# A change to a kernel

A Trainium2 kernel in raw Bass. Each change is traced through the code before it is run; then its result is given, and at the end why.

## The inputs

From the reference program:

~~~python
kernel_name = 'mk_conv_preact_d2_conv_nchw256_4965d5'
~~~

The reference program's inputs, by name, type and shape:

~~~text
x: float32 [8, 256, 56, 56]
L0_conv_dw_off_w: float32 [256, 1, 7, 7]
L0_conv_dw_off_b: float32 [256]
L0_conv_pw_off_w: float32 [18, 256, 1, 1]
L0_conv_pw_off_b: float32 [18]
L0_conv_dw_msk_w: float32 [256, 1, 7, 7]
L0_conv_dw_msk_b: float32 [256]
L0_conv_pw_msk_w: float32 [9, 256, 1, 1]
L0_conv_pw_msk_b: float32 [9]
L0_conv_weight: float32 [256, 256, 3, 3]
L0_conv_bias: float32 [256]
L1_conv_conv_w: float32 [256, 1024]
L1_conv_gamma: float32 [256]
L1_conv_beta: float32 [256]
~~~

## The kernel

This version passes the check below. Parts that the changes do not touch are left out, as marked.

~~~python
from contextlib import ExitStack
# ... lines 2 to 7 stand in the diff
ACT = mybir.ActivationFunctionType
B, C, H, W = 8, 256, 56, 56
P = 128
CH = C // P
HW = H * W
ROWS = 8
NG = H // ROWS
GP = ROWS * W
TROWS = 2
NT = ROWS // TROWS
TP = TROWS * W
K = 9
# ... lines 20 to 31 stand in the diff
SPLIT = 5 * NT
UH = H // 2
# ... lines 34 to 48 stand in the diff
    with ExitStack() as ctx:
        def sb(name, shape, dt=F32):
            return ctx.enter_context(nc.sbuf_tensor(name, shape, dt))
# ... lines 52 to 58 stand in the diff
        bias_s = sb("bias_s", [P, CH])
        gamma_s = sb("gamma_s", [P, CH])
        beta_s = sb("beta_s", [P, CH])
        ident = sb("ident", [P, P])
        sel = sb("sel", [P, NO])
# ... lines 64 to 72 stand in the diff
        clamped = sb("clamped", [TP, NT, 2 * K])
        cell_i = sb("cell_i", [TP, NT, 2 * K], I32)
# ... lines 75 to 87 left out
        slots_all = sb("slots", [P, SLOTS, 4, C])
        slots = slots_all[0:TP]
        comb = sb("comb", [TP, SBUFS, C])
# ... lines 91 to 99 stand in the diff
        ybuf = sb("ybuf", [P, 2, GP])
        st_y = sb("st_y", [P, CH, B * NG, 6])
        bn = sb("bn", [P, CH, 8])
        banks = [ctx.enter_context(nc.psum_tensor(f"bank{i}", [P, 512], F32)) for i in range(8)]
# ... lines 104 to 118 stand in the diff
        z_ready = sem("z_ready")
        z_copied = sem("z_copied")
        off_ready = sem("off_ready")
        front_dve = sem("front_dve")
        idx_ready = sem("idx_ready")
        idx_staged = sem("idx_staged")
        slot_claimed = sem("slot_claimed")
        sp_passed, dve_passed, pe_passed = sem("sp_passed"), sem("dve_passed"), sem("pe_passed")
# ... lines 127 to 131 left out
        combined = sem("combined")
        comb_read = sem("comb_read")
        samp_ready = sem("samp_ready")
        samp_copied = sem("samp_copied")
# ... lines 136 to 142 stand in the diff
        x1_normed = sem("x1_normed")
        x1_extended = sem("x1_extended")
        y_mm = sem("y_mm")
        y_chain = sem("y_chain")
        y_ready = sem("y_ready")
        rows_free = sem("rows_free")
        ybuf_free = sem("ybuf_free")
# ... lines 150 to 167 stand in the diff
            return n // NT, n % NT
# ... lines 169 to 186 stand in the diff
            last_front()
            second_image(B - 2)
# ... lines 189 to 196 left out
        def _(sp):
# ... lines 198 to 213 left out
            ):
                sp.dma_start(dst, src).then_inc(loaded, 16)
# ... lines 216 to 238 stand in the diff
                        sp.sem_inc(sp_passed, 1)
# ... lines 240 to 257 stand in the diff
                    sp.dma_start(x1_v[bass.ds(bb, 1), :, :, bass.ds(j * GP, GP)]
# ... lines 259 to 301 stand in the diff
                    return
                g = bb * NG + j
                ring = g % RING
                pool.wait_ge(idx_ready, g + 1 + PRIMED)
                def stage_indices(buf, n_staged):
                    nc.gpsimd.tensor_copy(buf[:].rearrange("p t k -> p (t k)"),
                                          idx_ring[:, bass.ds(ring, 1), :].rearrange("p a n -> p (a n)"))\
# ... lines 309 to 315 stand in the diff
                        stage_indices(idx_b, 2)
                    buf = idx_a if n < SPLIT else idx_b
                    pool.wait_ge(combined, after_combined(g, n - SLOTS))
                    pool.sem_inc(slot_claimed, 1)
                    pool.indirect_dma_start(
                        slots[:, n % SLOTS, :, :].rearrange("p s c -> p (s c)"), None,
                        tables[bp].rearrange("e s c -> e (s c)"),
                        bass.IndirectOffsetOnAxis(ap=buf[:, t, k:k + 1], axis=0),
                    ).then_inc(gathered[n % SLOTS], 16)
# ... lines 325 to 339 stand in the diff
            dve.sem_inc(combined, SLOTS)
            dve.wait_ge(setup_dve, 1)
            dve.wait_ge(loaded, N_LOADS * 16)
            for c in range(CH):
                for kx in range(KS):
                    for f, lo, hi in ((0, 0, 2 * K), (1, 2 * K, NO)):
                        n = hi - lo
                        taps = dw_tmp[:, f, c, :].rearrange("p (y x) -> p y x", x=KS)[:, :, kx:kx + 1]
# ... lines 348 to 355 stand in the diff
                                                   dwb_s[:, f, c:c + 1], None, ALU.add)
            last.then_inc(setup_dve, 1)
            src = [l1_tmp[:, i * CH * C:(i + 1) * CH * C].rearrange("p (m o) -> p m o", m=CH) for i in range(3)]
            sums = l1_tmp[:, 3 * CH * C:5 * CH * C].rearrange("p (a m o) -> p a m o", a=2, m=CH)
            scale = 0.5 / 16
# ... lines 361 to 368 left out
            for i, s in ((1, scale), (2, scale), (3, scale), (4, -scale)):
                last = nc.vector.tensor_scalar(w_l1[:, :, i, :], w_l1[:, :, i, :], s, None, ALU.mult)
            last.then_inc(setup_dve, 1)
            dve.wait_ge(setup_pe, 1)
            nc.vector.tensor_tensor(bias_row, off_ps[0:TP, 0:NO], pwb_tmp, ALU.add).then_inc(setup_dve, 1)
            dve.wait_ge(setup_dve, 6)
# ... lines 375 to 380 stand in the diff
                dve.sem_inc(dve_passed, 1)
                nc.vector.bn_aggr(q[:, 0:2], stats).then_inc(s["dve"], 1)
                dve.wait_ge(s["dve"], n * 5 + 1)
                nc.vector.scalar_tensor_tensor(q[:, 1:2], q[:, 0:1], q[:, 0:1], q[:, 1:2],
                                               ALU.mult, ALU.add).then_inc(s["dve"], 1)
                dve.wait_ge(s["pe"], n + 1)
                nc.vector.tensor_copy(q[:, 2:4], stat_ps[kind]).then_inc(s["dve"], 1)
                dve.wait_ge(s["dve"], n * 5 + 3)
                nc.vector.scalar_tensor_tensor(q[:, 6:7], q[:, 2:3], q[:, 2:3], q[:, 3:4],
                                               ALU.mult, ALU.subtract).then_inc(s["dve"], 1)
                dve.wait_ge(s["std"], n + 1)
                nc.vector.reciprocal(q[:, 4:5], q[:, 7:8]).then_inc(s["dve"], 1)
# ... lines 393 to 410 stand in the diff
                def after(i):
                    dve.wait_ge(front_dve, first + i)
                dve.wait_ge(off_ready, f + 1 + PRIMED)
                nc.vector.tensor_tensor(pos[:], off_ps[0:TP, 0:NT * NO].rearrange("p (t o) -> p t o", o=NO),
                                        base[:, bass.ds(j * NT, NT), :], ALU.add).then_inc(front_dve, 1)
# ... lines 416 to 427 left out
                nc.vector.tensor_tensor(frac[:], clamped[:], cell[:], ALU.subtract).then_inc(front_dve, 1)
                nc.vector.scalar_tensor_tensor(row_f[:], cell[:, :, 0:K], float(TS), cell[:, :, K:2 * K],
                                               ALU.mult, ALU.add).then_inc(front_dve, 1)
                after(8)
                nc.vector.tensor_scalar(frac0[:], frac[:], -1.0, 1.0, ALU.mult, ALU.add).then_inc(front_dve, 1)
# ... lines 433 to 439 stand in the diff
                nc.vector.tensor_tensor(my[:, 0], frac0[:, :, 0:K], pos[:, :, 2 * K:NO], ALU.mult)\
                    .then_inc(front_dve, 1)
                after(11)
                for cy in range(2):
                    for cx in range(2):
                        dst = wt_ring[:, bass.ds(ring, 1), 2 * cy + cx, :].rearrange("p a (t k) -> p (a t) k", t=NT)
                        last = nc.vector.tensor_tensor(dst, my[:, cy], (frac if cx else frac0)[:, :, K:2 * K],
# ... lines 447 to 468 left out
            def last_front():
                indices_and_weights(B * NG - 1, NG - 1)
            def step(fb, bb, lb, j, fp, bp, last=False):
# ... lines 472 to 477 stand in the diff
                            second_layer(lb, j, m)
                    return
# ... lines 480 to 485 stand in the diff
                        second_layer(lb, j, Y_AT.index(k - 1))
                if not last:
                    first_tap(g + 1)
                dve.wait_ge(tap_done, g * K + K + PRIMED)
                dve.wait_ge(xres_loaded, g * 16 + 16)
# ... lines 491 to 498 left out
            def second_layer(lb, j, m):
                done = lb * (CH * NG * 3) + j * (CH * 3) + 3 * m
# ... lines 501 to 503 left out
                for odd in range(2):
                    ins = nc.vector.scalar_tensor_tensor(
# ... lines 506 to 540 left out
            for m in range(CH):
                dve.wait_ge(bn_std, 4 * CH)
                nc.vector.tensor_tensor(bn[:, m, 5:6], bn[:, m, 0:1], bn[:, m, 4:5], ALU.mult).then_inc(bn_std, 1)
            for m in range(CH):
                dve.wait_ge(bn_std, 5 * CH)
# ... lines 546 to 556 stand in the diff
            def std(kind, n):
                s, q = norm[kind], nrm[kind]
# ... lines 559 to 574 stand in the diff
                    act.wait_ge(gathered[n % SLOTS], g * (GATHERS // SLOTS * 16) + 16 * (n // SLOTS + 1))
                    act.wait_ge(comb_read, g * GATHERS + (n + 1))
                    nc.scalar.mul(comb[:, n % SBUFS, :], slots[:, n % SLOTS, 0, :], wts0[:, t, k:k + 1])\
                        .then_inc(product, 1)
            def first_tap(g):
# ... lines 580 to 585 left out
                act.wait_ge(wts0_staged, g + 1)
# ... lines 587 to 604 stand in the diff
                    for i in range(ZS):
                        part = slice(32 * i, 32 * i + 32)
# ... lines 607 to 609 left out
                def copy_u():
                    act.wait_ge(u_ready, lb * (NG + 1) + (j + 2))
                    half_rows(bass.ds(j * UR + (1 + UR), UR))
                if lb is not None:
# ... lines 614 to 629 stand in the diff
                            act.wait_ge(samp_ready, g * K + (k + 1))
                        else:
                            act.wait_ge(comb_read, g * GATHERS + (SBUFS + NT * (k + 1)))
                        act.wait_ge(tap_done, g * K + k + PRIMED)
                        nc.scalar.copy(samp[:, c, :], samp_ps[c][:, 0:GP]).then_inc(samp_copied, 1)
                for k in range(K):
                    if k + 1 < K:
# ... lines 637 to 649 stand in the diff
                    nc.scalar.activation(x1img[:, m, cols], x1img[:, m, cols], ACT.Identity,
                                         bias=nrm[f"m{m}"][:, 5:6], scale=nrm[f"m{m}"][:, 4:5])\
                        .then_inc(x1_normed, 1)
# ... lines 653 to 657 left out
            def second_image(b):
# ... lines 659 to 668 left out
                act.wait_ge(y_ready, b * (CH * NG) + PRIMED)
                act.wait_ge(u_ready, b * (NG + 1) + 1)
# ... lines 671 to 677 stand in the diff
            act.wait_ge(bn_std, CH)
            for m in range(CH):
                nc.scalar.activation(bn[:, m, 2:3], bn[:, m, 1:2], ACT.Sqrt, bias=eps_s[:, 0:1], scale=1.0)\
# ... lines 681 to 690 stand in the diff
            pe.wait_ge(loaded, N_LOADS * 16)
            pe.wait_ge(setup_dve, 2)
            for f, lo, hi in ((0, 0, 2 * K), (1, 2 * K, NO)):
                for c in range(CH):
                    last = nc.tensor.matmul(off_ps[0:TP, lo:hi], dwb_wide[:, f, c, :], pw_s[:, c, lo:hi],
# ... lines 696 to 698 left out
            for primed in (rows_turned, off_ready, z_ready, tap_done):
                pe.sem_inc(primed, PRIMED)
            pe.wait_ge(setup_dve, SETUP_DVE)
            def stat(kind, n):
                s = norm[kind]
# ... lines 704 to 736 stand in the diff
                    for t in range(NT):
                        ins = nc.tensor.matmul(off_ps[0:TP, t * NO:(t + 1) * NO],
                                               z_s[:, t * TP:(t + 1) * TP], sel[:], start=True, stop=True)
                    ins.then_inc(off_ready, 1)
# ... lines 741 to 750 stand in the diff
                    if m == 0:
                        pe.wait_ge(y_ready, lb * (CH * NG) + j * CH + PRIMED)
                    else:
                        pe.wait_ge(y_ready, lb * (CH * NG) + j * CH + 1 + PRIMED)
                    for c in range(CH):
                        ins = nc.tensor.matmul(y_ps[:, 0:GP], w_l1[:, c, 0, m * P:(m + 1) * P],
# ... lines 757 to 769 left out
                def turn_samples(k):
                    for c in range(CH):
                        pe.wait_ge(samp_copied, g * (2 * K) + 2 * k + PRIMED)
                        for t in range(NT):
                            n = k * NT + t
                            pe.wait_ge(combined, after_combined(g, n))
                            ins = nc.tensor.transpose(samp_ps[c][:, t * TP:(t + 1) * TP],
# ... lines 777 to 781 left out
                def tap(k):
# ... lines 783 to 785 left out
                    for m in range(CH):
                        for c in range(CH):
                            ins = nc.tensor.matmul(out_ps[m][:, 0:GP], w_def[:, c, k, m * P:(m + 1) * P],
                                                   samp[:, c, :], start=(k == 0 and c == 0),
                                                   stop=(k == K - 1 and c == CH - 1))
                    ins.then_inc(tap_done, 1)
                for k in range(K):
# ... lines 793 to 807 stand in the diff
                    pe.wait_ge(u_copied, b * (4 * (NG + 1) + 1) + PRIMED)
                else:
                    pe.wait_ge(u_copied, b * (4 * (NG + 1) + 1) + piece * 4 + 1 + PRIMED)
                for m in range(CH):
                    for i in range(4 * CH):
                        q, c = i // CH, i % CH
                        pix = x1img[:, c, cols].rearrange("p (r a w d) -> p a d r w", a=2, d=2, w=UH)
                        ins = nc.tensor.matmul(off_ps[:, UCOL + m * UR * UH:UCOL + (m + 1) * UR * UH],
# ... lines 816 to 823 left out
def kernel(**inputs):
# ... lines 825 to 827 left out
    a = {k: np.asarray(v) for k, v in inputs.items()}
# ... lines 829 to 835 stand in the diff
        "dw": np.stack([a["L0_conv_dw_off_w"].reshape(C, KS * KS), a["L0_conv_dw_msk_w"].reshape(C, KS * KS)])
            .reshape(2, CH, P, KS * KS).transpose(2, 0, 1, 3),
# ... lines 838 to 864 left out
~~~

## The check

Each version is built for the chip and then run in the instruction-level simulator with its race detector on. The run must end, and the outputs must be finite and agree with the reference within bounds. A version can fail by a data race, a semaphore race, a deadlock, NaN or inf, wrong values, a read of memory that it has not written, or a refusal by the build. The simulator fills memory that was never written with NaN and refuses most reads of bytes that still belong to an earlier tile.

## Change 1, to the kernel above

~~~diff
--- before.py
+++ after.py
@@ -2,6 +2,7 @@
 import concourse.bass as bass
 from concourse import mybir
 F32 = mybir.dt.float32
+F32R = mybir.dt.float32r
 I32 = mybir.dt.int32
 U32 = mybir.dt.uint32
 ALU = mybir.AluOpType
@@ -20,12 +21,18 @@
 NO = 3 * K
 KS = 7
 PAD = KS // 2
-WP = W + 2 * PAD
 ZS = 4
-ZX = W + ZS - 1
+ZX = W + ZS
 ZW = ROWS * ZX
-TS = H + 2
-TE = -(-TS * TS // TP) * TP
+ABOVE = ROWS - PAD
+NP = (ABOVE + H + PAD) // ROWS
+WR = ROWS + 2 * PAD
+WC = W + 2 * PAD + 2
+TS = W + 2
+TR = NP * ROWS + 1
+TE = TR * TS
+WRITTEN = NP * 64
+ZEROS = 6
 GATHERS = K * NT
 SLOTS = 9
 SBUFS = 6
@@ -34,15 +41,16 @@
 UR = ROWS // 2
 UP = UH + 2
 UCOL = 128
-Y_AT = (4, 5)
+U_AT = 0
+Z_AT = K - KS
+Y_AT = (1, 3)
 RING = NG + 1
 EPS = 1e-5
 PRIMED = 1
-def build(nc, x, pw, pwb, dw, dwb, wdef, bias, wl1, gamma, beta, ident_in, sel_in, gavg_in, grid_in, out):
+def build(nc, x, xp, pw, pwb, dw, dwb, wdef, bias, wl1, gamma, beta, ident_in, sel_in, gavg_in, grid_in, out):
     tables = [nc.dram_tensor(f"table{i}", (TE, 4, C), F32, kind="Internal").ap() for i in range(2)]
     x1_d = nc.dram_tensor("x1_d", (B, C, HW), F32, kind="Internal").ap()
     y_d = nc.dram_tensor("y_d", (B, C, HW), F32, kind="Internal").ap()
-    x_v = x.rearrange("b (m p) h w -> b p m (h w)", p=P)
     x1_v = x1_d.rearrange("b (m p) n -> b p m n", p=P)
     y_v = y_d.rearrange("b (m p) n -> b p m n", p=P)
     out_v = out.rearrange("b (m p) h w -> b p m (h w)", p=P)
@@ -52,7 +60,8 @@
         def sem(name):
             return ctx.enter_context(nc.semaphore(name))
         w_def = sb("w_def", [P, CH, K, C])
-        w_z = sb("w_z", [P, CH, KS, 2, P])
+        w_zh = sb("w_zh", [P, CH, KS, 2, P], F32R)
+        w_zl = sb("w_zl", [P, CH, KS, 2, P], F32R)
         w_l1 = sb("w_l1", [P, CH, 5, C])
         pw_s = sb("pw_s", [P, CH, NO])
         dwb_s = sb("dwb_s", [P, 2, CH])
@@ -64,9 +73,14 @@
         gavg = sb("gavg", [P, P])
         base = sb("base", [TP, NG * NT, NO])
         eps_s = sb("eps_s", [P, 1])
-        raw = sb("raw", [P, HW])
-        xpad = sb("xpad", [P, CH, WP, ZX + ZS])
-        stage = sb("stage", [P, CH, ROWS, W])
+        raw = sb("raw", [P, CH, ROWS, W])
+        ahead = sb("ahead", [P, CH, GP])
+        keep = sb("keep", [P, NG])
+        edge_b = sb("edge_b", [P, CH, NG])
+        low_b = sb("low_b", [P, CH])
+        xn = sb("xn", [P, CH, ROWS, W])
+        win_h = sb("win_h", [P, CH, WR, WC], F32R)
+        win_l = sb("win_l", [P, CH, WR, WC], F32R)
         rows_t = sb("rows_t", [W, ROWS, C])
         z_s = sb("z_s", [P, GP])
         pos = sb("pos", [TP, NT, NO])
@@ -91,9 +105,10 @@
         samp = sb("samp", [P, CH, GP])
         xres = sb("xres", [P, CH, GP])
         x1img = sb("x1img", [P, CH, HW + GP])
-        st_n = sb("st_n", [P, NG, 6])
+        NORMS = ("n0", "n1", "m0", "m1")
+        st_n = sb("st_n", [P, CH, NG, 6])
         st_m = sb("st_m", [P, CH, NG, 6])
-        nrm = {k: sb(f"nrm_{k}", [P, 8]) for k in ("n", "m0", "m1")}
+        nrm = {k: sb(f"nrm_{k}", [P, 8]) for k in NORMS}
         upad = sb("upad", [P, CH, 1 + UR * (NG + 1), UP])
         vert = sb("vert", [P, ROWS, UP])
         resized = sb("resized", [P, ROWS, W])
@@ -104,15 +119,23 @@
         z_ps, out_ps, samp_ps, y_ps = banks[0], banks[2:4], banks[4:6], banks[1]
         off_ps, rows_ps = banks[6], banks[7]
         u_ps = off_ps[:, UCOL:UCOL + CH * UR * UH].rearrange("p (m r w) -> p m r w", m=CH, w=UH)
-        stat_ps = {"n": off_ps[:, 496:498], "m0": off_ps[:, 500:502], "m1": off_ps[:, 504:506]}
+        stat_ps = {k: off_ps[:, 496 + 4 * i:498 + 4 * i] for i, k in enumerate(NORMS)}
         loaded = sem("loaded")
         setup_dve = sem("setup_dve")
         setup_pe = sem("setup_pe")
         zero_src = sem("zero_src")
         zeroed = sem("zeroed")
         raw_loaded = sem("raw_loaded")
-        norm = {k: {s: sem(f"{k}_{s}") for s in ("dve", "pe", "std", "ready", "done")} for k in ("n", "m0", "m1")}
-        staged = sem("staged")
+        norm = {k: {s: sem(f"{k}_{s}") for s in ("dve", "pe", "std", "ready")} for k in NORMS}
+        edges_ready = sem("edges_ready")
+        img0_loaded = sem("img0_loaded")
+        ahead_loaded = sem("ahead_loaded")
+        ahead_read = sem("ahead_read")
+        shifted = sem("shifted")
+        low_ready = sem("low_ready")
+        xn_ready = sem("xn_ready")
+        high_ready = sem("high_ready")
+        rest_ready = sem("rest_ready")
         rows_turned = sem("rows_turned")
         rows_copied = sem("rows_copied")
         table_written = [sem(f"table_written{i}") for i in range(2)]
@@ -136,7 +159,6 @@
         tap_done = sem("tap_done")
         xres_loaded = sem("xres_loaded")
         x1_ready = sem("x1_ready")
-        x1_stats = sem("x1_stats")
         x1_stored = sem("x1_stored")
         u_ready = sem("u_ready")
         u_copied = sem("u_copied")
@@ -150,18 +172,26 @@
         y_stored = [sem(f"y_stored{i}") for i in range(2)]
         bn_chain = sem("bn_chain")
         bn_std = sem("bn_std")
-        in_y = [sem(f"in_y{m}") for m in range(CH)]
-        in_x1 = [sem(f"in_x1{m}") for m in range(CH)]
+        in_y = [sem(f"in_y{i}") for i in range(4)]
+        in_x1 = [sem(f"in_x1{i}") for i in range(4)]
         relu_done = sem("relu_done")
         sum_done = sem("sum_done")
-        out_stored = [sem(f"out_stored{m}") for m in range(CH)]
+        out_stored = [sem(f"out_stored{i}") for i in range(4)]
+        QP = HW // 2
+        def y_quarter(i):
+            return slots_flat[:, i * QP:(i + 1) * QP]
+        def x1_quarter(i):
+            return x1img[:, i // 2, i % 2 * QP:(i % 2 + 1) * QP]
         N_LOADS = 16
-        SETUP_DVE = 7
+        SETUP_DVE = 10
         l1_tmp = slots_all[:, 0:6, :, :].rearrange("p s a c -> p (s a c)")
-        zeros = slots_all[:, 6:9, :, :].rearrange("p s a c -> p (s a c)")
+        slots_flat = slots_all[:].rearrange("p s a c -> p (s a c)")
+        zeros = slots_flat[:, 5 * CH * C:5 * CH * C + C]
+        img0 = slots_flat[:, SLOTS * 4 * C - CH * HW:].rearrange("p (j m n) -> p j m n", j=NG, m=CH)
         dw_tmp = x1img[:, 0, 0:2 * CH * KS * KS].rearrange("p (f c k) -> p f c k", f=2, c=CH)
         pwb_tmp = x1img[0:TP, 0, 512:512 + NO]
-        grid_tmp = x1img[0:TP, 1, 0:NG * NT * NO].rearrange("p (t o) -> p t o", o=NO)
+        w_z = x1img[:, 1, 0:CH * KS * 2 * P].rearrange("p (c k h n) -> p c k h n", c=CH, k=KS, h=2)
+        grid_tmp = x1img[0:TP, 0, 2100:2100 + NG * NT * NO].rearrange("p (t o) -> p t o", o=NO)
         dwb_wide = x1img[:, 0, 1024:1024 + 2 * CH * TP].rearrange("p (f c n) -> p f c n", f=2, c=CH)
         bias_row = x1img[0:TP, 0, 2048:2048 + NO]
         def gather_no(n):
@@ -169,18 +199,18 @@
         def after_combined(g, n):
             return g * GATHERS + (SLOTS + n + 1)
         def schedule(eng, norm_image, second_image, step, first_tap=lambda g: None, last_front=lambda: None):
-            norm_image(0)
+            norm_image(0, 0)
             step(0, None, None, 0, 0, None)
             with eng.Fori(1, NG) as j:
                 step(0, None, None, j, 0, None)
-            norm_image(1)
+            norm_image(1, 1)
             first_tap(0)
             with eng.Fori(0, NG) as j:
                 step(1, 0, None, j, 1, 0)
             with eng.Fori(0, (B - 2) // 2) as pair:
                 for i in range(2):
                     b = pair * 2 + (i + 1)
-                    norm_image(b + 1)
+                    norm_image(b + 1, i)
                     second_image(b - 1)
                     with eng.Fori(0, NG) as j:
                         step(b + 1, b, b - 1, j, i, 1 - i)
@@ -216,23 +246,56 @@
             for i in range(3):
                 sp.dma_start(l1_tmp[:, i * CH * C:(i + 1) * CH * C].rearrange("p (m o) -> p m o", m=CH),
                              wl1[1 + i].rearrange("(m p) o -> p m o", p=P)).then_inc(loaded, 16)
+            sp.dma_start(img0, x[0:NG].rearrange("g p m n -> p g m n")).then_inc(img0_loaded, 16)
             sp.wait_ge(zero_src, 1)
             for table in tables:
-                sp.dma_start(table.rearrange("(p n) s c -> p n (s c)", p=TP),
-                             slots[:, SLOTS - 1:SLOTS].rearrange("p n s c -> p n (s c)")
-                             .broadcast_to((TP, TE // TP, 4 * C))).then_inc(zeroed, 16)
-            def norm_image(b):
-                for c in range(CH):
-                    sp.wait_ge(norm["n"]["done"], 2 * b + c + PRIMED)
-                    sp.dma_start(raw[:, :], x_v[bass.ds(b, 1), :, c, :].rearrange("b p n -> p (b n)"))\
-                        .then_inc(raw_loaded, 16)
+                rows = table.rearrange("(r e) s c -> r e s c", e=TS)
+                for dy in range(2):
+                    for dx in range(2):
+                        span = rows[1 - dy:TR - dy, :, 2 * dy + dx, :]
+                        span = span[:, TS - 2:TS, :] if dx else span[:, 0:TS:TS - 1, :]
+                        sp.dma_start(span, zeros[0:TR - 1, :].rearrange("p (a c) -> p a c", a=1)
+                                     .broadcast_to((TR - 1, 2, C))).then_inc(zeroed, 16)
+                    sp.dma_start(rows[dy * (TR - 1), :, 2 * dy:2 * dy + 2, :],
+                                 zeros[0:TS, :].rearrange("p (a c) -> p a c", a=1).broadcast_to((TS, 2, C)))\
+                        .then_inc(zeroed, 16)
+            def load_piece(n):
+                sp.wait_ge(xn_ready, n + PRIMED)
+                sp.sem_inc(sp_passed, 1)
+                sp.dma_start(raw[:].rearrange("p m r w -> p (m r w)"),
+                             xp[bass.ds(n % (B * NP), 1)].rearrange("a p n -> p (a n)")).then_inc(raw_loaded, 16)
+            def store_rows(fb, piece, fp):
+                n = fb * NP + piece
+                sp.wait_ge(rows_copied, n * 4 + 4 + PRIMED)
+                if not isinstance(fb, int):
+                    sp.wait_ge(combined, (fb - 1) * (NG * GATHERS) + SLOTS)
+                for dy in range(2):
+                    for dx in range(2):
+                        rows = tables[fp].rearrange("(r e) s c -> r e s c", e=TS)
+                        span = rows[bass.ds(piece * ROWS + (1 - dy), ROWS), 1 - dx:1 - dx + W, 2 * dy + dx, :]
+                        sp.dma_start(span.rearrange("r e c -> e r c"), rows_t[:])\
+                            .then_inc(table_written[fp], 16)
+            def rows_stored(fb, piece, fp):
+                sp.wait_ge(table_written[fp], fb // 2 * WRITTEN + (piece * 64 + 64))
+                sp.sem_inc(rows_free, 1)
+            def norm_image(b, fp):
+                load_piece(b * NP + 1)
+                store_rows(b, 0, fp)
+                rows_stored(b, 0, fp)
             def step(fb, bb, lb, j, fp, bp, last=False):
                 if bb is not None:
                     g = bb * NG + j
                     sp.wait_ge(x1_ready, g * 2 + PRIMED)
                     sp.sem_inc(sp_passed, 1)
-                    sp.dma_start(xres[:], x_v[bass.ds(bb, 1), :, :, bass.ds(j * GP, GP)]
-                                 .rearrange("b p m n -> p (b m) n")).then_inc(xres_loaded, 16)
+                    sp.dma_start(xres[:], x[bass.ds(g, 1)].rearrange("b p m n -> p (b m) n"))\
+                        .then_inc(xres_loaded, 16)
+                if fb is not None:
+                    f = fb * NG + j
+                    load_piece(fb * NP + j + 2)
+                    sp.wait_ge(ahead_read, f + PRIMED)
+                    sp.sem_inc(sp_passed, 1)
+                    sp.dma_start(ahead[:], x[bass.ds((f + NG) % (B * NG), 1)].rearrange("b p m n -> p (b m) n"))\
+                        .then_inc(ahead_loaded, 16)
                 if lb is not None:
                     for m in range(CH):
                         sp.wait_ge(y_ready, lb * (CH * NG) + j * CH + (m + 1) + PRIMED)
@@ -240,18 +303,7 @@
                         sp.dma_start(y_v[bass.ds(lb, 1), :, m, bass.ds(j * GP, GP)]
                                      .rearrange("b p n -> p (b n)"), ybuf[:, m, :]).then_inc(y_stored[m], 16)
                 if fb is not None:
-                    f = fb * NG + j
-                    first_two = isinstance(fb, int)
-                    sp.wait_ge(rows_copied, f * 4 + 4 + PRIMED)
-                    sp.wait_ge(zeroed, 2 * 16)
-                    if not first_two:
-                        sp.wait_ge(combined, (fb - 1) * (NG * GATHERS) + SLOTS)
-                    for dy in range(2):
-                        for dx in range(2):
-                            first = j * (ROWS * TS) + ((1 - dy) * TS + (1 - dx))
-                            span = tables[fp][bass.ds(first, ROWS * TS), 2 * dy + dx, :]
-                            sp.dma_start(span.rearrange("(r e) c -> e r c", e=TS)[0:W], rows_t[:])\
-                                .then_inc(table_written[fp], 16)
+                    store_rows(fb, j + 1, fp)
                 if bb is not None:
                     sp.wait_ge(x1_ready, g * 2 + 2 + PRIMED)
                     sp.sem_inc(sp_passed, 1)
@@ -259,43 +311,47 @@
                                  .rearrange("b p m n -> p (b m) n"),
                                  x1img[:, :, bass.ds(j * GP, GP)]).then_inc(x1_stored, 16)
                 if fb is not None:
-                    sp.wait_ge(table_written[fp], fb // 2 * (NG * 64) + (j * 64 + 64))
-                    sp.sem_inc(rows_free, 1)
+                    rows_stored(fb, j + 1, fp)
                 if lb is not None:
                     for m in range(CH):
                         sp.wait_ge(y_stored[m], lb * (NG * 16) + (j * 16 + 16))
                         sp.sem_inc(ybuf_free, 1)
             def second_image(b):
                 pass
+            load_piece(0)
             schedule(sp, norm_image, second_image, step)
             for i in range(2):
                 sp.wait_ge(y_stored[i], B * NG * 16)
             sp.wait_ge(x1_stored, B * NG * 16)
             sp.wait_ge(y_mm, B * CH * NG)
-            def load_half(b, m):
-                sp.dma_start(xpad[:, m].rearrange("p h w -> p (h w)")[:, 0:HW],
-                             y_v[bass.ds(b, 1), :, m, :].rearrange("b p n -> p (b n)")).then_inc(in_y[m], 16)
-                sp.dma_start(x1img[:, m, 0:HW],
-                             x1_v[bass.ds(b, 1), :, m, :].rearrange("b p n -> p (b n)")).then_inc(in_x1[m], 16)
-            def store_half(b, m):
-                sp.wait_ge(sum_done, b * CH + (m + 1))
-                sp.dma_start(out_v[bass.ds(b, 1), :, m, :].rearrange("b p n -> p (b n)"),
-                             x1img[:, m, 0:HW]).then_inc(out_stored[m], 16)
-            for m in range(CH):
-                load_half(0, m)
+            def load_quarter(b, i):
+                m, cols = i // 2, slice(i % 2 * QP, i % 2 * QP + QP)
+                sp.dma_start(y_quarter(i), y_v[bass.ds(b, 1), :, m, cols].rearrange("b p n -> p (b n)"))\
+                    .then_inc(in_y[i], 16)
+                sp.dma_start(x1_quarter(i), x1_v[bass.ds(b, 1), :, m, cols].rearrange("b p n -> p (b n)"))\
+                    .then_inc(in_x1[i], 16)
+            def store_quarter(b, i):
+                m, cols = i // 2, slice(i % 2 * QP, i % 2 * QP + QP)
+                sp.wait_ge(sum_done, b * 4 + (i + 1))
+                sp.dma_start(out_v[bass.ds(b, 1), :, m, cols].rearrange("b p n -> p (b n)"), x1_quarter(i))\
+                    .then_inc(out_stored[i], 16)
+            for i in range(4):
+                load_quarter(0, i)
             with sp.Fori(0, B - 1) as b:
-                for m in range(CH):
-                    store_half(b, m)
-                for m in range(CH):
-                    sp.wait_ge(out_stored[m], b * 16 + 16)
-                    load_half(b + 1, m)
-            for m in range(CH):
-                store_half(B - 1, m)
-            for m in range(CH):
-                sp.wait_ge(out_stored[m], B * 16)
+                for i in range(4):
+                    store_quarter(b, i)
+                    if i >= 1:
+                        sp.wait_ge(out_stored[i - 1], b * 16 + 16)
+                        load_quarter(b + 1, i - 1)
+                sp.wait_ge(out_stored[3], b * 16 + 16)
+                load_quarter(b + 1, 3)
+            for i in range(4):
+                store_quarter(B - 1, i)
+            for i in range(4):
+                sp.wait_ge(out_stored[i], B * 16)
         @block.gpsimd
         def _(pool):
-            def norm_image(b):
+            def norm_image(b, fp):
                 pass
             def step(fb, bb, lb, j, fp, bp, last=False):
                 if bb is None:
@@ -309,7 +365,7 @@
                         .then_inc(idx_staged, 1)
                     pool.wait_ge(idx_staged, g * 2 + n_staged)
                 stage_indices(idx_a, 1)
-                pool.wait_ge(table_written[bp], bb // 2 * (NG * 64) + NG * 64)
+                pool.wait_ge(table_written[bp], bb // 2 * WRITTEN + WRITTEN)
                 for n in range(GATHERS):
                     k, t = gather_no(n)
                     if n == SPLIT:
@@ -325,15 +381,18 @@
             def second_image(b):
                 pass
             pool.wait_ge(setup_dve, SETUP_DVE)
-            pool.wait_ge(zeroed, 2 * 16)
+            pool.wait_ge(zeroed, 2 * ZEROS * 16)
             schedule(pool, norm_image, second_image, step)
         @block.vector
         def _(dve):
-            for primed in (x1_ready, idx_ready, y_ready):
+            for primed in (x1_ready, idx_ready, y_ready, ahead_read, rest_ready):
                 dve.sem_inc(primed, PRIMED)
             nc.vector.memset(zeros, 0.0).then_inc(zero_src, 1)
-            nc.vector.memset(xpad[:].rearrange("p m h w -> p (m h w)"), 0.0)
-            nc.vector.memset(w_z[:].rearrange("p m k h n -> p (m k h n)"), 0.0)
+            for win in (win_h, win_l):
+                nc.vector.memset(win[:].bitcast(F32).rearrange("p m h w -> p (m h w)"), 0.0)
+            nc.vector.memset(w_z.rearrange("p m k h n -> p (m k h n)"), 0.0)
+            nc.vector.memset(keep[:, 0:NG - 1], 1.0)
+            nc.vector.memset(keep[:, NG - 1:NG], 0.0)
             nc.vector.memset(z_s[:], 0.0)
             nc.vector.memset(eps_s[:], EPS)
             nc.vector.memset(dwb_wide.rearrange("p f c n -> p (f c n)"), 0.0).then_inc(setup_dve, 1)
@@ -348,8 +407,6 @@
                         dst = w_z[:, c, :, kx // 4, 32 * (kx % 4) + lo:32 * (kx % 4) + hi]
                         nc.vector.tensor_tensor(dst, pw_s[:, c:c + 1, lo:hi].broadcast_to((P, KS, n)),
                                                 taps.broadcast_to((P, KS, n)), ALU.mult)
-                    if kx == KS - 1 and c == CH - 1:
-                        break
             for f in range(2):
                 for c in range(CH):
                     last = nc.vector.tensor_scalar(dwb_wide[:, f, c, :], dwb_wide[:, f, c, :],
@@ -375,6 +432,15 @@
             nc.vector.tensor_tensor(base[:], grid_tmp,
                                     bias_row.rearrange("p (a o) -> p a o", a=1).broadcast_to((TP, NG * NT, NO)),
                                     ALU.add).then_inc(setup_dve, 1)
+            dve.wait_ge(setup_dve, 7)
+            nc.vector.tensor_copy(w_zh[:], w_z).then_inc(setup_dve, 1)
+            dve.wait_ge(setup_dve, 8)
+            nc.vector.tensor_tensor(w_zl[:], w_z, w_zh[:].bitcast(F32), ALU.subtract).then_inc(setup_dve, 1)
+            dve.wait_ge(img0_loaded, 16)
+            for j in range(NG):
+                for m in range(CH):
+                    last = nc.vector.bn_stats(st_n[:, m, j, :], img0[:, j, m, :])
+            last.then_inc(setup_dve, 1)
             dve.wait_ge(setup_dve, SETUP_DVE)
             def norm_chain(kind, stats, n):
                 s, q = norm[kind], nrm[kind]
@@ -393,18 +459,27 @@
                 dve.wait_ge(s["dve"], n * 5 + 5)
                 nc.vector.tensor_scalar(q[:, 5:6], q[:, 2:3], q[:, 4:5], -1.0,
                                         ALU.mult, ALU.mult).then_inc(s["ready"], 1)
-            def norm_image(b):
-                for c in range(CH):
-                    dve.wait_ge(raw_loaded, b * 32 + 16 * (c + 1))
-                    for i in range(NG):
-                        last = nc.vector.bn_stats(st_n[:, i, :], raw[:, i * GP:(i + 1) * GP])
-                    last.then_inc(x1_stats, 1)
-                    dve.wait_ge(x1_stats, b * 2 + (c + 1))
-                    if c == 0:
-                        dve.wait_ge(norm["n"]["done"], 2 * b + PRIMED)
-                    else:
-                        dve.wait_ge(norm["n"]["done"], 2 * b + 1 + PRIMED)
-                    norm_chain("n", st_n[:].rearrange("p a b -> p (a b)"), b * 2 + c)
+            def norm_image(b, fp):
+                dve.wait_ge(ahead_read, b * NG + PRIMED)
+                dve.wait_ge(xn_ready, b * NP + PRIMED)
+                for m in range(CH):
+                    kind = f"n{m}"
+                    norm_chain(kind, st_n[:, m].rearrange("p a b -> p (a b)"), b)
+                    dve.wait_ge(norm[kind]["ready"], b + 1)
+                    nc.vector.tensor_scalar(edge_b[:, m, :], keep[:], nrm[kind][:, 5:6], None, ALU.mult)\
+                        .then_inc(edges_ready, 1)
+                split(b * NP)
+            def split(n):
+                dve.wait_ge(high_ready, n + 1 + PRIMED)
+                nc.vector.tensor_tensor(win_l[:, :, WR - ROWS:WR, PAD:PAD + W], xn[:],
+                                        win_h[:, :, WR - ROWS:WR, PAD:PAD + W].bitcast(F32), ALU.subtract)\
+                    .then_inc(rest_ready, 1)
+            def look_ahead(f, j):
+                dve.wait_ge(ahead_loaded, f * 16 + 16)
+                for m in range(CH):
+                    ins = nc.vector.bn_stats(st_n[:, m, bass.ds(j, 1), :].rearrange("p a b -> p (a b)"),
+                                             ahead[:, m, :])
+                ins.then_inc(ahead_read, 1)
             def indices_and_weights(f, j):
                 steps = 11
                 first = f * steps
@@ -433,7 +508,7 @@
                 ring = f % RING
                 nc.vector.tensor_scalar(
                     idx_ring[:, bass.ds(ring, 1), :].rearrange("p a (t k) -> p (a t) k", t=NT), row_f[:],
-                    float(TS + 1), None, ALU.add)
+                    float((ABOVE + 1) * TS + 1), None, ALU.add)
                 nc.vector.tensor_tensor(my[:, 1], frac[:, :, 0:K], pos[:, :, 2 * K:NO], ALU.mult)\
                     .then_inc(front_dve, 1)
                 after(9)
@@ -472,6 +547,9 @@
                 last_group = (j + (NG - 1)) % NG
                 if fb is not None and bb is None and not isinstance(j, int):
                     indices_and_weights(fb * NG + j - 1, last_group)
+                if fb is not None and bb is None:
+                    split(fb * NP + j + 1)
+                    look_ahead(fb * NG + j, j)
                 if bb is None:
                     if lb is not None:
                         for m in range(CH):
@@ -480,6 +558,10 @@
                 g = bb * NG + j
                 for k in range(1, K):
                     combine(g, k)
+                    if fb is not None and k == 1:
+                        split(fb * NP + j + 1)
+                    if fb is not None and k == 6:
+                        look_ahead(fb * NG + j, j)
                     if fb is not None and k == 4:
                         indices_and_weights(fb * NG + j - 1, last_group)
                     if lb is not None and k - 1 in Y_AT:
@@ -546,11 +628,10 @@
                 nc.vector.tensor_tensor(bn[:, m, 6:7], beta_s[:, m:m + 1], bn[:, m, 5:6], ALU.subtract)\
                     .then_inc(bn_std, 1)
             with dve.Fori(0, B) as b:
-                for m in range(CH):
-                    dve.wait_ge(relu_done, b * CH + (m + 1))
-                    dve.wait_ge(in_x1[m], b * 16 + 16)
-                    nc.vector.tensor_tensor(x1img[:, m, 0:HW], x1img[:, m, 0:HW],
-                                            xpad[:, m].rearrange("p h w -> p (h w)")[:, 0:HW], ALU.add)\
+                for i in range(4):
+                    dve.wait_ge(relu_done, b * 4 + (i + 1))
+                    dve.wait_ge(in_x1[i], b * 16 + 16)
+                    nc.vector.tensor_tensor(x1_quarter(i), x1_quarter(i), y_quarter(i), ALU.add)\
                         .then_inc(sum_done, 1)
         @block.scalar
         def _(act):
@@ -559,16 +640,54 @@
                 act.wait_ge(s["dve"], n * 5 + 4)
                 nc.scalar.activation(q[:, 7:8], q[:, 6:7], ACT.Sqrt, bias=eps_s[:, 0:1], scale=-1.0)\
                     .then_inc(s["std"], 1)
-            def norm_image(b):
-                for c in range(CH):
-                    n = b * 2 + c
-                    std("n", n)
-                    act.wait_ge(norm["n"]["ready"], n + 1)
+            def copy_rows(n, q):
+                act.wait_ge(rows_turned, n * 4 + (q + 1) + PRIMED)
+                if q == 0:
+                    act.wait_ge(rows_free, n + PRIMED)
+                nc.scalar.copy(rows_t[:, 2 * q:2 * q + 2, :],
+                               rows_ps[0:W, :].rearrange("p (r c) -> p r c", r=2)).then_inc(rows_copied, 1)
+            def take_piece(b, piece):
+                n = b * NP + piece
+                act.wait_ge(raw_loaded, n * 16 + 16)
+                act.wait_ge(rows_turned, n * 4 + PRIMED)
+                act.wait_ge(rest_ready, n + PRIMED)
+                first = isinstance(piece, int) and piece == 0
+                for m in range(CH):
+                    scale, shift = nrm[f"n{m}"][:, 4:5], nrm[f"n{m}"][:, 5:6]
+                    if first:
+                        nc.scalar.copy(xn[:, m, 0:ABOVE, :], raw[:, m, 0:ABOVE, :])
+                        ins = nc.scalar.activation(xn[:, m, ABOVE:ROWS, :], raw[:, m, ABOVE:ROWS, :],
+                                                   ACT.Identity, bias=shift, scale=scale)
+                    else:
+                        if m == 0:
+                            act.wait_ge(xn_ready, n + PRIMED)
+                            nc.scalar.copy(low_b[:].rearrange("p (m a) -> p m a", a=1),
+                                           edge_b[:, :, bass.ds(piece - 1, 1)]).then_inc(low_ready, 1)
+                        nc.scalar.activation(xn[:, m, 0:ABOVE, :], raw[:, m, 0:ABOVE, :],
+                                             ACT.Identity, bias=shift, scale=scale)
+                        if m == 0:
+                            act.wait_ge(low_ready, b * NG + piece)
+                        ins = nc.scalar.activation(xn[:, m, ABOVE:ROWS, :], raw[:, m, ABOVE:ROWS, :],
+                                                   ACT.Identity, bias=low_b[:, m:m + 1], scale=scale)
+                ins.then_inc(xn_ready, 1)
+                if not first:
+                    act.wait_ge(z_ready, b * NG + (piece - 1) + PRIMED)
+                    act.wait_ge(high_ready, n + PRIMED)
+                    for win in (win_h, win_l):
+                        ins = nc.scalar.copy(win[:, :, 0:WR - ROWS, :], win[:, :, ROWS:WR, :].bitcast(F32))
+                    ins.then_inc(shifted, 1)
+                    act.wait_ge(shifted, b * NG + piece)
+                else:
                     act.wait_ge(z_ready, b * NG + PRIMED)
-                    nc.scalar.activation(xpad[:, c, PAD:PAD + H, PAD:PAD + W],
-                                         raw[:].rearrange("p (h w) -> p h w", w=W), ACT.Identity,
-                                         bias=nrm["n"][:, 5:6], scale=nrm["n"][:, 4:5])\
-                        .then_inc(norm["n"]["done"], 1)
+                act.wait_ge(xn_ready, n + 1 + PRIMED)
+                nc.scalar.copy(win_h[:, :, WR - ROWS:WR, PAD:PAD + W], xn[:]).then_inc(high_ready, 1)
+            def norm_image(b, fp):
+                for m in range(CH):
+                    std(f"n{m}", b)
+                act.wait_ge(edges_ready, b * CH + CH)
+                take_piece(b, 0)
+                for q in range(4):
+                    copy_rows(b * NP, q)
             def products(g, k):
                 for t in range(NT):
                     n = k * NT + t
@@ -587,18 +706,6 @@
                 products(g, 0)
             def step(fb, bb, lb, j, fp, bp, last=False):
                 f = None if fb is None else fb * NG + j
-                def stage_rows():
-                    act.wait_ge(norm["n"]["done"], fb * 2 + 2 + PRIMED)
-                    act.wait_ge(rows_turned, f * 4 + PRIMED)
-                    for c in range(CH):
-                        nc.scalar.copy(stage[:, c], xpad[:, c, bass.ds(j * ROWS + PAD, ROWS), PAD:PAD + W])\
-                            .then_inc(staged, 1)
-                def copy_rows(q):
-                    act.wait_ge(rows_turned, f * 4 + (q + 1) + PRIMED)
-                    if q == 0:
-                        act.wait_ge(rows_free, f + PRIMED)
-                    nc.scalar.copy(rows_t[:, 2 * q:2 * q + 2, :],
-                                   rows_ps[0:W, :].rearrange("p (r c) -> p r c", r=2)).then_inc(rows_copied, 1)
                 def copy_z():
                     act.wait_ge(z_ready, f + 1 + PRIMED)
                     act.wait_ge(off_ready, f + PRIMED)
@@ -614,16 +721,14 @@
                     normalise(lb, bass.ds(j * GP + GP, GP))
                 if bb is None:
                     if fb is not None:
-                        stage_rows()
+                        take_piece(fb, j + 1)
                         for q in range(4):
-                            copy_rows(q)
+                            copy_rows(fb * NP + j + 1, q)
                         copy_z()
                     if lb is not None:
                         copy_u()
                     return
                 g = bb * NG + j
-                if fb is not None:
-                    stage_rows()
                 def copy_samples(k):
                     for c in range(CH):
                         if c == 0:
@@ -637,13 +742,15 @@
                         products(g, k + 1)
                     elif not last:
                         first_tap(g + 1)
+                    if fb is not None and k == 0:
+                        take_piece(fb, j + 1)
                     copy_samples(k)
                     if fb is not None:
-                        if k < 4:
-                            copy_rows(k)
-                        if k == KS - 1:
+                        if Z_AT <= k < Z_AT + 4:
+                            copy_rows(fb * NP + j + 1, k - Z_AT)
+                        if k == Z_AT + KS - 1:
                             copy_z()
-                    if lb is not None and k == 2:
+                    if lb is not None and k == U_AT:
                         copy_u()
             def normalise(b, cols):
                 for m in range(CH):
@@ -671,7 +778,7 @@
                 half_rows(slice(1, 1 + UR))
                 act.wait_ge(u_copied, b * (4 * (NG + 1) + 1) + 4 + PRIMED)
                 nc.scalar.copy(upad[:, :, 0, :], upad[:, :, 1, :]).then_inc(u_copied, 1)
-            for primed in (norm["n"]["done"], x1_normed, u_copied, rows_copied, z_copied, samp_copied):
+            for primed in (xn_ready, high_ready, x1_normed, u_copied, rows_copied, z_copied, samp_copied):
                 act.sem_inc(primed, PRIMED)
             act.wait_ge(setup_dve, 1)
             schedule(act, norm_image, second_image, step, first_tap)
@@ -681,10 +788,10 @@
                     .then_inc(bn_std, 1)
             act.wait_ge(bn_std, 6 * CH)
             with act.Fori(0, B) as b:
-                for m in range(CH):
-                    act.wait_ge(in_y[m], b * 16 + 16)
-                    y = xpad[:, m].rearrange("p h w -> p (h w)")[:, 0:HW]
-                    nc.scalar.activation(y, y, ACT.Relu, bias=bn[:, m, 6:7], scale=bn[:, m, 4:5])\
+                for i in range(4):
+                    act.wait_ge(in_y[i], b * 16 + 16)
+                    nc.scalar.activation(y_quarter(i), y_quarter(i), ACT.Relu, bias=bn[:, i // 2, 6:7],
+                                         scale=bn[:, i // 2, 4:5])\
                         .then_inc(relu_done, 1)
         @block.tensor
         def _(pe):
@@ -704,33 +811,36 @@
                 pe.wait_ge(s["dve"], n * 5 + 2)
                 nc.tensor.matmul(stat_ps[kind], gavg[:], nrm[kind][:, 0:2], start=True, stop=True)\
                     .then_inc(s["pe"], 1)
-            def norm_image(b):
-                for c in range(CH):
-                    stat("n", b * 2 + c)
+            def turn_rows(n, q):
+                if q == 0:
+                    pe.wait_ge(xn_ready, n + 1 + PRIMED)
+                pe.wait_ge(rows_copied, n * 4 + q + PRIMED)
+                pe.sem_inc(pe_passed, 1)
+                for r in range(2):
+                    for c in range(CH):
+                        ins = nc.tensor.transpose(rows_ps[0:W, r * C + c * P:r * C + (c + 1) * P],
+                                                  xn[:, c, 2 * q + r, :], ident[:])
+                ins.then_inc(rows_turned, 1)
+            def norm_image(b, fp):
+                for m in range(CH):
+                    stat(f"n{m}", b)
+                for q in range(4):
+                    turn_rows(b * NP, q)
             def step(fb, bb, lb, j, fp, bp, last=False):
                 f = None if fb is None else fb * NG + j
                 def z_rows(ky):
                     if ky == 0:
-                        pe.wait_ge(norm["n"]["done"], fb * 2 + 2 + PRIMED)
+                        pe.wait_ge(rest_ready, fb * NP + j + 2 + PRIMED)
                         pe.wait_ge(z_copied, f * ZS + PRIMED)
                     for h in range(2):
                         for c in range(CH):
-                            rhs = xpad[:, c, bass.ds(j * ROWS + ky, ROWS), ZS * h:ZS * h + ZX]
-                            ins = nc.tensor.matmul(z_ps[:, 0:ZW], w_z[:, c, ky, h, :], rhs,
-                                                   start=(ky == 0 and h == 0 and c == 0),
-                                                   stop=(ky == KS - 1 and h == 1 and c == CH - 1))
+                            for i, (w, win) in enumerate(((w_zh, win_h), (w_zh, win_l), (w_zl, win_h))):
+                                ins = nc.tensor.matmul(z_ps[:, 0:ZW], w[:, c, ky, h, :],
+                                                       win[:, c, ky:ky + ROWS, ZS * h:ZS * h + ZX],
+                                                       start=(ky == 0 and h == 0 and c == 0 and i == 0),
+                                                       stop=(ky == KS - 1 and h == 1 and c == CH - 1 and i == 2))
                     if ky == KS - 1:
                         ins.then_inc(z_ready, 1)
-                def turn_rows(q):
-                    if q == 0:
-                        pe.wait_ge(staged, f * 2 + 2)
-                    pe.wait_ge(rows_copied, f * 4 + q + PRIMED)
-                    pe.sem_inc(pe_passed, 1)
-                    for r in range(2):
-                        for c in range(CH):
-                            ins = nc.tensor.transpose(rows_ps[0:W, r * C + c * P:r * C + (c + 1) * P],
-                                                      stage[:, c, 2 * q + r, :], ident[:])
-                    ins.then_inc(rows_turned, 1)
                 def offsets():
                     pe.wait_ge(z_copied, f * ZS + ZS + PRIMED)
                     pe.wait_ge(idx_ready, f + PRIMED)
@@ -741,10 +851,9 @@
                 def front(i):
                     if fb is None or i < 0:
                         return
-                    if i < KS:
-                        z_rows(i)
                     if i < 4:
-                        turn_rows(i)
+                        turn_rows(fb * NP + j + 1, i)
+                    z_rows(i)
                 def second_rows():
                     half_rows(lb, j + 1, bass.ds(j * GP + GP, GP))
                 def second_layer(m):
@@ -793,15 +902,15 @@
                     turn_samples(k)
                     if k >= 1:
                         tap(k - 1)
-                    front(k)
+                    front(k - Z_AT)
                     if lb is not None:
-                        if k == 2:
+                        if k == U_AT:
                             second_rows()
                         if k in Y_AT:
                             second_layer(Y_AT.index(k))
-                    if fb is not None and k == K - 1:
-                        offsets()
                 tap(K - 1)
+                if fb is not None:
+                    offsets()
             def half_rows(b, piece, cols):
                 pe.wait_ge(x1_normed, b * (2 * NG + 2) + piece * 2 + 2 + PRIMED)
                 if isinstance(piece, int):
@@ -829,7 +938,9 @@
     off_w = a["L0_conv_pw_off_w"].reshape(K, 2, C)
     off_b = a["L0_conv_pw_off_b"].reshape(K, 2)
     arrays = {
-        "x": a["x"],
+        "x": a["x"].reshape(B, CH, P, NG, GP).transpose(0, 3, 2, 1, 4).reshape(B * NG, P, CH, GP),
+        "xp": np.pad(a["x"], ((0, 0), (0, 0), (ABOVE, NP * ROWS - ABOVE - H), (0, 0)))
+            .reshape(B, CH, P, NP, GP).transpose(0, 3, 2, 1, 4).reshape(B * NP, P, CH * GP),
         "pw": np.concatenate([off_w[:, 0], off_w[:, 1], a["L0_conv_pw_msk_w"].reshape(K, C)]).T
             .reshape(CH, P, NO).transpose(1, 0, 2),
         "pwb": np.concatenate([off_b[:, 0], off_b[:, 1], a["L0_conv_pw_msk_b"]]),
~~~

### Trace

1. Hunks in order.
- Constants: ZX 60, ZW 480, ABOVE 5, NP 8, WR 14, WC 64, TS 58, TR 65, TE 3770, WRITTEN 512, ZEROS 6, U_AT 0, Z_AT 2, Y_AT (1, 3).
- Buffers: `w_z` becomes F32R `w_zh` and `w_zl`; `raw` shrinks; `xpad` and `stage` leave; `ahead`, `keep`, `edge_b`, `low_b`, `xn`, `win_h`, `win_l` arrive.
- `stat_ps` at columns 496, 500, 504 and 508; new semaphores; setup overlays `zeros`, `img0`, `w_z`, `grid_tmp`; SETUP_DVE 10.
- SP: edge zeroing, piece loads, look-ahead loads, `store_rows`, quarter-image tail.
- Pool: table and zero wait counts.
- DVE: memsets, split weights, initial stats, `split`, `look_ahead`, index constant, quarters.
- ACT: `take_piece`, moved row, z and u copies, quarters.
- PE: `turn_rows`, three-product `z_rows`, `offsets` after the last tap.
- Host: `x` relaid, padded `xp` added.

2. Space. The old weights, `xpad`, `raw` and `stage` took 14336+31248+12544+3584 = 61712 bytes. The new weights, windows, `raw`, `ahead` and `xn` take 28672+14336+3·3584 = 53760, plus 92 bytes of small tensors and 168 more for `st_n`. The total falls.

3. Setup overlays. `l1_tmp` is used up to element 5·512 = 2560. `zeros` is 2560..2816, and `img0` is 2944..9216. They are disjoint. `w_z` needs 2·7·2·128 = 3584 elements, exactly HW+GP, in half 1 of `x1img`. In half 0 lie 0..196, 512..539, 1024..1472, 2048..2075 and the grid at 2100..2856. There is no overlap.

4. Setup count. `base` gives 7, after which `w_zh` gives 8, `w_zl` 9 and the last `bn_stats` 10. PE, Pool and DVE wait for 10, so slots and `x1img` are not reused early. Every window memset precedes the dwb_wide memset, and ACT waits for `setup_dve` 1.

5. Can a table entry be left unwritten? For dx=0 the stores fill columns 1..56 and the zeros fill 0 and 57. For dx=1 the stores fill 0..55 and the zeros fill 56 and 57. For dy=0 the rows are 1..64 with zero row 0; for dy=1 they are 0..63 with zero row 64. That is six DMAs per table, and Pool waits 2·6·16 = 192. The store no longer waits for `zeroed`, but the byte sets are disjoint, so no order is needed between them.

6. Index. Padded row = image row + 5, and the entry row is cell + 6, which matches `(ABOVE + 1) * TS + 1`. If the left-out clamp keeps cells -1..56, entry rows 5..62 are read. Entry 62 refers to padded rows 61 and 62. Piece 7 makes those zero: raw is zero and `low_b` comes from `edge_b[:, :, 6]`, multiplied by keep 0. Piece 0 copies its five zero rows without bias.

7. Window. Group j needs padded rows 8j+2..8j+15. Piece j+1 occupies window rows 6..13, and rows 8..13 of the old window move to 0..5; source and destination are disjoint. Columns reach 4+60 = 64 = WC. The matmul has N = 480, inside one 512-element bank. Its three products accumulate in bank 0 with one start, as the Trainium skill's PSUM page requires for an accumulation group, and over the same columns and partitions each time.

8. Can ACT overwrite `xn` or a window in use? For piece n it waits `rows_turned` n·4+1 (PE transposes of n-1) and `rest_ready` n+1 (DVE split of n-1, itself behind `high_ready`). Before shifting it waits `z_ready` b·7+piece-1+1 and `high_ready` n+1. The new high rows follow `act.wait_ge(shifted, b * NG + piece)`: 1 on the first trip, 7 on image 0's last, 8 on image 1's first. DVE writes the new `win_l` rows only after `high_ready` n+2, and PE reads after `rest_ready` fb·8+j+3. The uses are closed on both sides.

9. `low_b`: its rewrite waits `xn_ready` n+1, so the previous readers are complete; its read waits `low_ready` b·7+piece. Norm scalars and `edge_b` are rewritten only after `dve.wait_ge(xn_ready, b * NP + PRIMED)`, hence after piece 7.

10. Loads. Piece 0 loads before the schedule, 1 in `norm_image`, j+2 in step j. Step 6 loads piece 8, the next image's first. Load n waits `xn_ready` n+1, so `raw` is free; ACT waits 16n+16. At fb=7, j=6 the index is 64 % 64 = 0. `ahead` waits `ahead_read` f+1 and DVE waits `ahead_loaded` 16f+16. One load is in flight per semaphore, so the shared-count problem described in the Trainium skill's DMA page does not occur.

11. Look-ahead stats for image 1 come from f = 0..6 reading slices 7..13, and `norm_image(1)` waits `ahead_read` 8. Each chain adds five `dve` increments per image, so `n * 5` with n=b fits. The statistic columns end at 510.

12. Table counts. A piece posts 64 and an image 512. `rows_stored` waits piece·64+64. `rows_copied` counts four per piece and `rows_free` one. The store for later images waits until image fb-2 has been combined, and norm_image(b+1, i) uses parity i.

13. Deadlock in a full step? ACT does products 1, then `take_piece`, which needs only the previous step's PE and DVE work and a raw load already issued. DVE combines k=1 and splits. PE at k=2 turns rows and starts z. z ends at k=8, and ACT's `copy_z` comes after samples 8. PE does tap 8, then `offsets`, which needs index f-1, computed by DVE at k=4. SP waits for ACT's k=0 before the `ahead` load, which DVE needs at k=6. No cycle forms.

14. Second layer. PE makes u at k=0 and ACT copies it at k=0. PE makes y half 0 at k=1 and DVE takes it at k=2; half 1 is made at 3 and taken at 4. `combine(3)` follows DVE half 0, which needs PE k=1, ACT's `copy_u` at k=0 and `ybuf_free` from SP's earlier y stores. That also closes. Its resize internals are left out.

15. Prologue steps without bb. The PE lines that call `front` there are left out. `front` lost its `i < KS` guard; the visible call passes at most 8-2 = 6. The unseen caller is not guessed at.

16. First image. DVE splits piece 0 after `high_ready` 2, ACT takes piece 1 after `rest_ready` 2, and PE starts z on `rest_ready` 3. PE's statistic for n1 waits for DVE's n1 chain, after DVE has read n0's result.

17. Operands. Window and weight values reach F32R through DVE and ACT outputs typed F32R; only the zero memsets write through a F32 view, and zero is exact in both. The Trainium skill does not say whether a build check objects. The high/low split keeps the error near fp32, omitting only low·low.

18. Tail. y quarters use 4·1568 = 6272 of 9216 slot elements. SP reaches them after every x1 store, which follows all sampling. Reloading a quarter waits `out_stored` b·16+16, after `sum_done` b·4+i+1. The relu and sum counts are four per image.

19. Host layout. `xp` pads 5 and 3 rows to 64, giving eight pieces of 448. `x` becomes (group, partition, half, pixel), matching `ahead`, `xres` and `img0`.

20. Weighing. No fault was found. The riskiest new access is the rolling window shared by ACT, DVE and PE, closed by `act.wait_ge(z_ready, b * NG + (piece - 1) + PRIMED)` with the `rest_ready` wait. What remains is a build check on F32R and the unseen prologue call. The forecast is a pass.

Verdict before the run: it passes the check (chance of passing: 77 in 100).

### Result

The version passed the check.

## Why change 1 passed

A near version deadlocked:

~~~text
DeadlockException: Deadlock detected!
simulate(): machine quiescent with 9 timeline(s) still parked — deadlock:
  Core 0: ACT waits for an instruction of its own.
  The program has branches, so an instruction said to be still to come may never run.
  Core 0: ACT is stuck at I-6035 (Activation, kernel.py:669): low_ready (Sem127) is 1 and must be >= 2. ACT I-6028 (TensorCopy, kernel.py:663) adds 1 on each pass of its loop, and ACT is stuck in that loop at I-6035; 3 more instructions would add to it.
[cut]
~~~

From that version to this one:

~~~diff
--- before.py
+++ after.py
@@ -652,7 +652,8 @@
                 act.wait_ge(rows_turned, n * 4 + PRIMED)
                 act.wait_ge(rest_ready, n + PRIMED)
+                first = isinstance(piece, int) and piece == 0
                 for m in range(CH):
                     scale, shift = nrm[f"n{m}"][:, 4:5], nrm[f"n{m}"][:, 5:6]
-                    if isinstance(piece, int):
+                    if first:
                         nc.scalar.copy(xn[:, m, 0:ABOVE, :], raw[:, m, 0:ABOVE, :])
                         ins = nc.scalar.activation(xn[:, m, ABOVE:ROWS, :], raw[:, m, ABOVE:ROWS, :],
@@ -670,5 +671,5 @@
                                                    ACT.Identity, bias=low_b[:, m:m + 1], scale=scale)
                 ins.then_inc(xn_ready, 1)
-                if not isinstance(piece, int):
+                if not first:
                     act.wait_ge(z_ready, b * NG + (piece - 1) + PRIMED)
                     act.wait_ge(high_ready, n + PRIMED)
~~~

The easiest place to break is the choice of branch in `take_piece`. `schedule` calls `step(0, None, None, 0, 0, None)` with a Python 0, so `piece` is the Python integer 1 there, although it is the image's second piece. `first = isinstance(piece, int) and piece == 0` keeps it off the first-piece path. Piece 1 therefore adds 1 to `low_ready` and passes `act.wait_ge(low_ready, b * NG + piece)` at 1. Piece 2, the first trip of the `Fori`, brings it to 2, and piece 7 to 7. `shifted` counts alike.

The near version tested only `isinstance(piece, int)`. Piece 1 took the plain copy and added nothing. Piece 2 then added the first 1 and waited for 0·7+2 = 2. The message says exactly this: ACT stuck, `low_ready` "is 1 and must be >= 2", and the instruction it names as adding 1 on each pass is in the loop where ACT is stuck. It also counts 3 more instructions that would add.

By the code, piece 1 had by then also left the window unshifted and its first five rows unnormalised. Had piece 2's wait passed, `shifted` would have been one short under the second test (not run). The rule comes from the code: waits use absolute counts, so every piece after 0 must increment once.

On a chip. No chip run of this version is shown, and a pass in the simulator leaves that open.

The trace in hindsight. The forecast was right. The counts in steps 8 and 9 decided it: `shifted` is "1 on the first trip", 8 at image 1's first, and `low_ready` waits b·7+piece. They hold only because the integer piece 1 takes the `not first` path. No step tested `first` against that call, so the main risk was counted past, not closed.

Step 2 is short: "plus 92 bytes of small tensors and 168 more" leaves out the fourth `nrm` tensor, 32 bytes; the additions are 292, and the total still falls.

Steps 6, 14 and 15 lean on left-out lines. The pass settles, for this checker, step 15's unseen prologue caller and step 17's doubt about a build check on F32R; its error stayed within the bounds.

To carry over. Where a helper picks its first-piece branch by the Python type of an index, list each peeled call made with a plain integer before the loop. Check that every piece which absolute wait counts include makes its increment.
